# A change to a kernel

A Trainium2 kernel in raw Bass. Each change is traced through the code before it is run; then its result is given, and at the end why.

## The inputs

From the reference program:

~~~python
kernel_name = 'mk_xattn_seq_d4_seqx_r8_57d083'
~~~

The reference program's inputs, by name, type and shape:

~~~text
x: float32 [4, 256, 256]
ctx_2048: float32 [4, 256, 256]
mask_BxS2_bf1: bool [4, 256]
mask_Bx1xSxS2_ff0: float32 [4, 1, 256, 256]
L0_xattn_ln1_scale: float32 [256]
L0_xattn_ln1_offset: float32 [256]
L0_xattn_wq1: float32 [256, 2048]
L0_xattn_bq1: float32 [2048]
L0_xattn_wk1: float32 [256, 2048]
L0_xattn_bk1: float32 [2048]
L0_xattn_wv1: float32 [256, 2048]
L0_xattn_bv1: float32 [2048]
L0_xattn_wo1: float32 [2048, 256]
L0_xattn_bo1: float32 [256]
L0_xattn_bias_k1: float32 [1, 1, 16, 128]
L0_xattn_bias_v1: float32 [1, 1, 16, 128]
L0_xattn_ln2_scale: float32 [256]
L0_xattn_ln2_offset: float32 [256]
L0_xattn_wq2: float32 [256, 2048]
L0_xattn_bq2: float32 [2048]
L0_xattn_wk2: float32 [256, 2048]
L0_xattn_bk2: float32 [2048]
L0_xattn_wv2: float32 [256, 2048]
L0_xattn_bv2: float32 [2048]
L0_xattn_wo2: float32 [2048, 256]
L0_xattn_bo2: float32 [256]
L0_xattn_bias_k2: float32 [1, 1, 16, 128]
L0_xattn_bias_v2: float32 [1, 1, 16, 128]
L0_xattn_ln_mlp_scale: float32 [256]
L0_xattn_ln_mlp_offset: float32 [256]
L0_xattn_w_fc1: float32 [256, 1024]
L0_xattn_b_fc1: float32 [1024]
L0_xattn_w_fc2: float32 [1024, 256]
L0_xattn_b_fc2: float32 [256]
L1_xattn_ln1_w: float32 [256]
L1_xattn_ln1_b: float32 [256]
L1_xattn_ln2_w: float32 [256]
L1_xattn_ln2_b: float32 [256]
L1_xattn_maa_x: float32 [256]
L1_xattn_maa_w1: float32 [256, 160]
L1_xattn_maa_w2: float32 [5, 32, 256]
L1_xattn_maa_stack: float32 [5, 256]
L1_xattn_time_decay: float32 [256]
L1_xattn_decay_w1: float32 [256, 64]
L1_xattn_decay_w2: float32 [64, 256]
L1_xattn_faaaa: float32 [32, 8]
L1_xattn_Wr: float32 [256, 256]
L1_xattn_Wk: float32 [256, 256]
L1_xattn_Wv: float32 [256, 256]
L1_xattn_Wg: float32 [256, 256]
L1_xattn_Wo: float32 [256, 256]
L1_xattn_gn_w: float32 [256]
L1_xattn_gn_b: float32 [256]
L1_xattn_ffn_maa_k: float32 [256]
L1_xattn_ffn_maa_r: float32 [256]
L1_xattn_ffn_Wk: float32 [256, 256]
L1_xattn_ffn_Wr: float32 [256, 256]
L1_xattn_ffn_Wv: float32 [256, 256]
L2_xattn_Wq: float32 [256, 256]
L2_xattn_Wk: float32 [256, 256]
L2_xattn_Wv: float32 [256, 256]
L2_xattn_Wo: float32 [256, 256]
L2_xattn_ln_gamma: float32 [256]
L2_xattn_ln_beta: float32 [256]
L2_xattn_gate: float32 [1]
L3_xattn_Wq: float32 [256, 256]
L3_xattn_bq: float32 [256]
L3_xattn_Wk: float32 [256, 64]
L3_xattn_bk: float32 [64]
L3_xattn_Wv: float32 [256, 64]
L3_xattn_bv: float32 [64]
L3_xattn_Wo: float32 [256, 256]
L3_xattn_bo: float32 [256]
L3_xattn_gamma: float32 [256]
L3_xattn_beta: float32 [256]
~~~

## The kernel

This version passes the check below. Parts that the changes do not touch are left out, as marked.

~~~python
from contextlib import ExitStack
import numpy as np
import concourse.bass as bass
from concourse import mybir
F32 = mybir.dt.float32
F32R = mybir.dt.float32r
U8 = mybir.dt.uint8
ALU = mybir.AluOpType
ACT = mybir.ActivationFunctionType
AX = mybir.AxisListType
P = 128
B, S, D = 4, 256, 256
TOK = B * S
NT = TOK // P
NC = D // P
# ... lines 16 to 19 left out
HALF = TOK // 2
# ... lines 21 to 32 left out
NHV = len(HVECS) * H0 + NF
ROWS = ['L0_xattn_bo1', 'L0_xattn_bo2', 'L0_xattn_b_fc2', 'L3_xattn_bo', 'L3_xattn_gamma', 'L3_xattn_beta']
class Chip:
# ... lines 36 to 44 left out
        self.rows = sb("rows_bc", [P, len(ROWS), D])
# ... lines 46 to 48 left out
    def semaphore(self, name):
        self.semaphores.append(self.nc.alloc_semaphore(name))
# ... lines 51 to 61 left out
class LayerNorm:
    def __init__(self, chip, stack, tag, rows, scale_of, offset_of, eps, hi=None, lo=None, plain=None, bank=0, room=None):
        sb = lambda n, s: stack.enter_context(chip.nc.sbuf_tensor(f"{tag}_{n}", s, F32))
        self.tag, self.chip, self.rows, self.scale_of, self.offset_of, self.eps = tag, chip, rows, scale_of, offset_of, float(eps)
        self.hi, self.lo, self.plain, self.bank, self.ready = hi, lo, plain, bank, None
        self.xn, self.full = room if room else (sb("normed", [P, NT, D]), sb("full", [P, 4, BANK]) if hi is not None else None)
        self.bn, self.mv, self.ve, self.rstd = sb("bn", [P, NT, 6]), sb("mean_var", [P, NT, 2]), sb("var_eps", [P, NT]), sb("rstd", [P, NT])
        self.stats, self.aggr, self.var_ok, self.rstd_ok, self.normed, self.turned, self.full_ok, self.hi_ok = (
            chip.semaphore(f"{tag}_{n}") for n in ("stats", "aggr", "var_ok", "rstd_ok", "normed", "turned", "full_ok", "hi_ok"))
# ... lines 71 to 91 left out
    def normalise(self, dve, h):
# ... lines 93 to 127 left out
def run_layernorm(chip, ln, prefetch=None, turns=(), vector_then=None, scalar_then=None):
    ps = chip.psum
    t_full, t_read = chip.semaphore(f"{ln.tag}_also_turned"), chip.semaphore(f"{ln.tag}_also_read")
    jobs = [(rows, out, n) for rows, out in turns for n in range(4)]
    bank = lambda k: ps[:, (4 + k) % 8, :]
# ... lines 133 to 164 left out
HB = B // 2
HT = HALF // P
# ... lines 167 to 169 left out
def layer0_orders():
# ... lines 171 to 174 left out
    def put(order, behind, *new):
        at = order.index(behind) + 1
        return order[:at] + list(new) + order[at:]
# ... lines 178 to 198 left out
def stage_layer0(chip, d, raw, prefetch):
    nc, ps = chip.nc, chip.psum
# ... lines 201 to 205 left out
    t_bank = lambda g: ps[:, 7, :].rearrange("p (k n) -> p k n", k=4)
# ... lines 207 to 214 left out
    with ExitStack() as st:
        sb = lambda n, s, t=F32: st.enter_context(nc.sbuf_tensor(f"a_{n}", s, t))
        sem = lambda n: chip.semaphore(f"a_{n}")
# ... lines 218 to 229 left out
        one = sb("ones", [P, 2])
# ... lines 231 to 241 left out
        ld = {n: sem(f"ld_w{n}") for n in 'qkvo'}
# ... lines 243 to 251 left out
        R = NHV // 2
# ... lines 253 to 260 left out
        two = lambda ap: ap.rearrange("p (b s) -> p b s", b=HB)
        def later(order, what, steps):
            out, held = [], []
            for s in order:
                out.append(s)
                held = [(t, n - 1) for t, n in held]
                out += [t for t, n in held if n == 0]
                held = [(t, n) for t, n in held if n > 0]
# ... lines 269 to 271 left out
        act_order = lambda order: ['R0' if s == 'S2' else s for s in later(order, 'E', 2) if s == 'S2' or s[0] != 'S']
        dve_order = lambda order: ['R0' if s == 'S2' else s for s in later(later(order, 'M', 1), 'I', 3) if s == 'S2' or s[0] != 'S']
        with nc.Block() as block:
            @block.sync
            def _(sp):
                def weights(n, j):
# ... lines 278 to 290 left out
                    dst = raw[n][:, :, :]
                    if j == LOOPS and n == 'v':
                        dst = dst.rearrange("p c (f n) -> p (c f) n", n=D)
                    sp.dma_start(dst, src).then_inc(ld[n], 16)
                def rows(dst, name, h, done):
                    sp.dma_start(dst[:, h * HT:(h + 1) * HT, :], tiles_of(d[name])[:, h * HT:(h + 1) * HT, :]).then_inc(done, 16)
# ... lines 297 to 311 left out
            def _(pool):
# ... lines 313 to 328 left out
                def cut_half(n, j, c):
# ... lines 330 to 332 left out
                    hi, lo = (whi[n], wlo[n])
                    if n == 'o' and j == LOOPS:
                        pool.wait_ge(acc_full, USE[LOOPS - 1, 'A3'] + 1)
                        hi, lo = w2b_hi, w2b_lo
# ... lines 337 to 583 left out
            def _(dve):
# ... lines 585 to 621 left out
                for i in range(-1, LOOPS + 1):
                    e = event_of(i)
                    t0 = e % 2 * HT
                    for s in dve_order(ORDER[i]):
# ... lines 626 to 707 left out
                        elif k == 'O':
                            rows = slice(half_of(i - 1) * HT + 2 * m, half_of(i - 1) * HT + 2 * m + 2)
                            dve.wait_ge(acc_full, n + 1)
                            dve.tensor_tensor(chip.x[:, rows, :], chip.x[:, rows, :], acc(n).rearrange("p (j n) -> p j n", j=2), ALU.add).then_inc(acc_free, 1)
                        elif k == 'F':
                            j = m + (8 if i == LOOPS else 0)
                            dst = [u_of(a, c, m) for a, c in ((q_hi, k_hi), (q_lo, k_lo))]
# ... lines 715 to 718 left out
                        elif k == 'G':
                            half = m // 2
                            rows = slice(half * HT + 2 * (m % 2), half * HT + 2 * (m % 2) + 2)
# ... lines 722 to 726 left out
KM = 32
# ... lines 728 to 731 left out
def layer1_memory(chip, st, d, raw):
# ... lines 733 to 739 left out
    ld = m['ld']
# ... lines 741 to 756 left out
def stage_rwkv(chip, m, xe, kT, vT, rT, wT, gT, make_ln):
    nc, ps = chip.nc, chip.psum
    w = m['w']
    HP = P // S1
    with ExitStack() as st:
        sb = lambda n, s, t=F32: st.enter_context(nc.sbuf_tensor(f"mix_{n}", s, t))
        sem = lambda n: chip.semaphore(f"mix_{n}")
# ... lines 764 to 766 left out
        scaled = sb("scaled", [P, 2, NC, TOK])
# ... lines 768 to 782 left out
        att, sq = scaled[:, 0], scaled[:, 1]
# ... lines 784 to 787 left out
        BANKS = {'low': (0, 1, 2, 3), 'mw': (4, 5, 6, 7), 'mk': (0, 1, 2, 3), 'd1': (4, 5), 'mv': (6, 7, 0, 1), 'mr': (2, 3, 4, 5),
# ... lines 789 to 791 left out
        bank_of = lambda key: BANKS[key[0]][key[1]]
        turn = {'mw': 'mk', 'mv': 'mr'}
        issue = [key for u in uses if u[0] not in turn.values() for key in [u[:2]] + ([(turn[u[0]], u[1])] if u[0] in turn else [])]
        made = {key: i + 1 for i, key in enumerate(issue)}
# ... lines 796 to 813 left out
        with nc.Block() as block:
            @block.tensor
            def _(pe):
                def begin(key):
                    n, bank = num[key], bank_of(key)
# ... lines 819 to 913 left out
            def _(dve):
# ... lines 915 to 928 left out
                def scale(i, x, n):
# ... lines 930 to 1026 left out
            def _(act):
                for i, (what, n, reader) in enumerate(uses):
# ... lines 1029 to 1034 left out
                    elif what == 'low':
                        dst, src = (lowA[:, half(n)], src) if n < 2 else (lowB[:, half(n)], src[0:KM, :])
# ... lines 1037 to 1066 left out
                for i, n in enumerate(SEQ):
                    act.wait_ge(var_full, i + 1)
                    act.activation(sq[:, n // 2, half(n)], ps[:, 4 + n, :], ACT.Ln, scale=1.0 / S1, bias=epsc[:, :]).then_inc(log_ok, 1)
                for i, n in enumerate(SEQ):
                    act.wait_ge(log_ok, i + 1)
                    act.activation(sq[:, n // 2, half(n)], sq[:, n // 2, half(n)], ACT.Exp, scale=-0.5).then_inc(rstd_ok, 1)
                ln.scalar(act)
def stage_channel_mix(chip, m, xe):
    nc, ps = chip.nc, chip.psum
    w = m['w']
    with ExitStack() as st:
        sb = lambda n, s, t=F32: st.enter_context(nc.sbuf_tensor(f"cm_{n}", s, t))
        sem = lambda n: chip.semaphore(f"cm_{n}")
# ... lines 1080 to 1088 left out
        with nc.Block() as block:
            @block.vector
            def _(dve):
                dve.tensor_copy(xe[:, :, :, 0:1], chip.vecs[:, :, PREV:PREV + B].unsqueeze(3)).then_inc(shifted, 1)
                dve.wait_ge(shifted, 1)
                for c in range(NC):
                    dve.tensor_tensor(sx[:, c, :, :], xe[:, c, :, 0:S], cur(c), ALU.subtract).then_inc(shifted, 1)
                for dst, v in ((xk, 'L1_xattn_ffn_maa_k'), (xr, 'L1_xattn_ffn_maa_r')):
                    for c in range(NC):
                        dve.wait_ge(shifted, c + 2)
                        dve.scalar_tensor_tensor(dst[:, c, :, :], sx[:, c, :, :], chip.vec(v, c), cur(c), ALU.mult, ALU.add).then_inc(mixed, 1)
                for n in range(4):
                    dve.wait_ge(r_ok, n + 1)
                    dve.scalar_tensor_tensor(kk[:, n // 2, half(n)], ps[:, n, :], 0.0, relu[:, n // 2, half(n)], ALU.max, ALU.mult).then_inc(kk_ok, 1)
                for q in range(4):
                    dve.wait_ge(th_ok, q + 1)
                    dve.tensor_scalar(gate[:, 2 * q:2 * q + 2, :], gate[:, 2 * q:2 * q + 2, :], 0.5, 0.5, ALU.mult, ALU.add).then_inc(g_ok, 1)
                for q in range(4):
                    dve.wait_ge(v_full, q + 1)
                    dve.wait_ge(g_ok, q + 1)
                    dve.tensor_tensor(t1[:, 2 * q:2 * q + 2, :], gate[:, 2 * q:2 * q + 2, :], ps[:, q, :].rearrange("p (j n) -> p j n", j=2), ALU.mult).then_inc(t_ok, 1)
# ... lines 1110 to 1112 left out
            def _(act):
# ... lines 1114 to 1116 left out
                for q in range(4):
                    act.wait_ge(r_full, q + 1)
                    act.activation(gate[:, 2 * q:2 * q + 2, :], ps[:, 4 + q, :].rearrange("p (j n) -> p j n", j=2), ACT.Tanh, scale=0.5).then_inc(th_ok, 1)
# ... lines 1120 to 1138 left out
class Small:
    def __init__(self, heads, kv_heads, width, scale, passes):
        self.H, self.KV, self.W, self.scale, self.passes = heads, kv_heads, width, scale, passes
        self.R = 32 // width
        self.G = heads // 4
        self.kv_cols = kv_heads * width
        self.per_chunk = P // (4 * width)
        self.KC = max(1, self.kv_cols // P)
        self.KR = min(P, self.kv_cols)
# ... lines 1148 to 1156 stand in the diff
def first_quad(l, b):
    return b * SMALL[l].G if l == 2 else N2 // 4 + b * SMALL[l].G
def on_scalar(i):
    return i % 4 == 2
def on_scalar_upto(i):
# ... lines 1162 to 1211 stand in the diff
        nonlocal maxima
        while maxima <= min(n, HEADS - 1):
            dve.append(('max', maxima))
            maxima += 1
            for when, what in list(later):
                if maxima > when:
                    dve.append(what)
                    later.remove((when, what))
    later = []
    for kind, p in pe:
        if kind == 'S' and p == 1:
            act.append(('shift', 2))
        if kind == 'T':
            at = p
            act.append(('exp', p))
        if kind == 'A' and p == QUADS - 1:
# ... lines 1228 to 1246 stand in the diff
                        later.append((at + 5, ('final', p[2])))
                    else:
                        dve.append(('final', p[2]))
        if at >= 0 and at < HEADS and (kind == 'T' and at not in behind or kind == 'F'):
            if at % 4 == 3 and at + 3 < HEADS:
# ... lines 1252 to 1267 stand in the diff
        for kind, p in order:
# ... lines 1269 to 1278 stand in the diff
        sem = lambda n: chip.semaphore(f"t_{n}")
        w2 = sb("l2_w", [P, 4, NC, D])
        w3 = {n: sb(f"l3_w{n}", [P, NC, SMALL[3].kv_cols if n in 'kv' else D]) for n in 'qkvo'}
        masks2 = sb("mask2", [P, B, S])
        gate = sb("gate", [P, 1])
        bk3, bv3, nq = sb("l3_bk", [SMALL[3].kv_cols, 1]), sb("l3_bv", [P, SMALL[3].kv_cols]), sb("l3_neg_bq", [P, NC])
        aT, cT, xT = sb("ctx_normed_T", [P, NC, TOK]), sb("ctx_T", [P, NC, TOK]), sb("x_T", [P, NC, HALF])
        qs, ks = sb("q_stack", [P, 2, 8, HALF], F32R), sb("k_stack", [P, 2, 8, HALF], F32R)
        v_ones2 = sb("v_ones", [P, 2, 4, SMALL[2].KV, 32])
        q_hi, q_lo, k_hi, k_lo = (sb(n, [P, NC, HALF], F32R) for n in ("q_hi", "q_lo", "k_hi", "k_lo"))
        ring = sb("sums", [P, 2, 8, S])
# ... lines 1290 to 1293 left out
        mask3 = chip.ctx
        mask8 = pT[:, 7, 0:B * S // 4].bitcast(U8)
        spare = [qs[:, h, 4:8, :].rearrange("p g n -> p (g n)") for h in range(2)]
        selq = {2: spare[0][:, 0:512].rearrange("p (a g j r w) -> p a g j r w", a=2, g=2, j=4, r=2), 3: sb("place_q", [P, 2, 4, 4, 4, 8], F32R)}
        selk = {2: spare[0][:, 512:768].rearrange("p (a g j r w) -> p a g j r w", a=1, g=2, j=4, r=2),
                3: spare[1].rearrange("p (a g j r w) -> p a g j r w", a=2, g=8, j=4, r=4)}
        reused = aT[:, :, :].rearrange("p c n -> p (c n)")
        att, att_T = reused[:, 0:512].rearrange("p (u n) -> p u n", u=2), reused[:, 512:1024]
        y = reused[:, 1024:2048].rearrange("p (a t n) -> p a t n", a=2, t=2)
        flat = lambda ap, t, k: ap.rearrange("p (t h e) -> p t h e", t=t, h=k)
        v_ones = {(2, h): v_ones2[:, h] for h in range(2)}
        v_ones[3, 0] = flat(w2[:, 0:2, :, :].rearrange("p a c n -> p (a c n)"), 4, 8)
        v_ones[3, 1] = flat(masks2[:, :, :].rearrange("p b s -> p (b s)"), 4, 8)
        weight = lambda l, n: w2[:, 'qkvo'.index(n)] if l == 2 else w3[n]
        ld = {n: sem(f"ld_{n}") for n in ('q2', 'k2', 'v2', 'o2', 'mask2', 'gate', 'q3', 'k3', 'v3', 'o3', 'bk3', 'bv3', 'mask3')}
        f_full, act_free, dve_free, hi_ok = sem("piece_full"), sem("piece_read_act"), sem("piece_read_dve"), sem("hi_ok")
        s_full, s_read, shifted, act_shifted, turned, exp_ok, a_done, kept = (
            sem(n) for n in ("scores_full", "scores_read", "shifted", "shifted_act", "turned", "exp_ok", "sums_done", "sums_kept"))
        zeroed, placed, scaled, ones, bo_ok, mask_ok, mask_steps, gate_ok, inv_ok, bias_ok = (
            sem(n) for n in ("zeroed", "placed", "scaled", "ones", "bo_ok", "mask_ok", "mask_steps", "gate_ok", "inv_ok", "bias_ok"))
        stats, aggr, var_ok, rstd_ok, y_ok, z_ok, o_ok, stored = (
            sem(f"fin_{n}") for n in ("stats", "aggr", "var_ok", "rstd_ok", "y_ok", "z_ok", "o_ok", "stored"))
        ln = LayerNorm(chip, st, "ln_ctx", chip.ctx, lambda c: chip.vec('L2_xattn_ln_gamma', c), lambda c: chip.vec('L2_xattn_ln_beta', c),
                       EPS0, room=(pT[:, 0:4, :].rearrange("p k (u n) -> p (k u) n", u=2), None))
# ... lines 1318 to 1325 stand in the diff
                ranks = [rank[who][p] for p in pieces if evictor(p) == who]
                if ranks:
# ... lines 1328 to 1337 stand in the diff
            @block.sync
            def _(sp):
                def whole(dst, name, what):
                    sp.dma_start(dst, d[name].rearrange("(c p) n -> p c n", p=P)).then_inc(ld[what], 16)
                whole(w2[:, 0], 'L2_xattn_Wq_T', 'q2')
                whole(w2[:, 1], 'L2_xattn_Wk_T', 'k2')
                sp.dma_start(mask8, d['mask_BxS2_bf1'].rearrange("(a b) s -> a (b s)", a=1).to_broadcast([P, B * S])).then_inc(ld['mask2'], 16)
                sp.dma_start(gate[:, :], d['L2_xattn_gate'].rearrange("(a n) -> a n", a=1).to_broadcast([P, 1])).then_inc(ld['gate'], 16)
# ... lines 1346 to 1349 left out
                sp.dma_start(bk3[:, :], d['L3_xattn_bk'].rearrange("(n a) -> n a", a=1)).then_inc(ld['bk3'], 16)
                sp.dma_start(bv3[:, :], d['L3_xattn_bv'].rearrange("(a n) -> a n", a=1).to_broadcast([P, SMALL[3].kv_cols])).then_inc(ld['bv3'], 16)
                made(sp, ('CT', 1, 1))
                sp.wait_ge(ln.normed, NT)
                sp.dma_start(mask3[:, :, :], d['mask_Bx1xSxS2_ff0'].rearrange("b a (u p) t -> p (b a u) t", p=P)).then_inc(ld['mask3'], 16)
# ... lines 1355 to 1357 left out
                sp.wait_ge(stored, 16 * B)
            @block.tensor
            def _(pe):
                def project(p, src):
                    kind, l, h, c = p
# ... lines 1363 to 1374 stand in the diff
                            pe.wait_ge(ln.normed, 4 * h + 4)
                        src = {'XT2': chip.x, 'CT': chip.ctx, 'AT': ln.xn}[kind]
                        for t in range(4):
                            mm = pe.transpose(bank[:, t * P:(t + 1) * P], src[:, 4 * h + t, c * P:(c + 1) * P], chip.ident[:, :])
                    elif kind == 'XT3':
                        landed(pe, [('OP', 2, p[1])])
                        for c in range(NC):
                            for u in range(2):
# ... lines 1383 to 1389 stand in the diff
                        _, l, h, c = p
                        landed(pe, [('AT' if l == 2 else 'CT', h, k) for k in range(NC)])
                        mm = project(p, aT if l == 2 else cT)
                    elif kind == 'V':
                        _, l, h, n = p
                        pe.wait_ge(ld[f'v{l}'], 16)
# ... lines 1396 to 1402 left out
                    elif kind in ('SQ', 'SK'):
                        _, l, h, g = p
                        sh = SMALL[l]
# ... lines 1406 to 1419 left out
                    elif kind == 'OT':
                        _, l, b, u, q = p
                        pe.wait_ge(kept, first_quad(l, b) + 4 * q + 4)
# ... lines 1423 to 1430 left out
                    else:
                        _, l, b = p
                        pe.wait_ge(ld[f'o{l}'], 16)
                        landed(pe, [('OB', l, b)])
                        for u in range(2):
                            for c in range(NC):
                                mm = pe.matmul(bank[:, u * D:(u + 1) * D], att_T[:, (2 * u + c) * P:(2 * u + c + 1) * P], weight(l, 'o')[:, c, :], start=c == 0, stop=c == NC - 1)
                    mm.then_inc(f_full, 1)
# ... lines 1439 to 1448 stand in the diff
                    for q in range(2):
                        for k in range(sh.passes):
                            for i in (2 * s, 2 * s + 1):
                                j = i % 4
                                mm = pe.matmul(s_bank(i)[:, q * S:(q + 1) * S], qs[rows(j), b // 2, e // 4, at + q * P:at + (q + 1) * P],
                                               ks[rows(j), b // 2, k * sh.G + e // 4, at:at + S],
# ... lines 1455 to 1464 stand in the diff
                        pe.wait_ge(shifted, i + 1 - on_scalar_upto(i))
                    for t in range(2):
                        for q in range(2):
                            mm = pe.transpose(t_bank(i)[:, t * S + q * P:t * S + (q + 1) * P], sc[:, i % SC, q, t * P:(t + 1) * P], chip.ident[:, :])
# ... lines 1469 to 1490 stand in the diff
                    elif kind == 'T':
                        turn(what)
                    else:
                        sums(what)
            @block.scalar
# ... lines 1496 to 1502 stand in the diff
                        e = act.activation(cT[:, p[2], hc(p[1])], src, ACT.Copy)
                    elif kind == 'AT':
                        e = act.activation(aT[:, p[2], hc(p[1])], src, ACT.Identity, scale=ln.scale_of(p[2]), bias=ln.offset_of(p[2]))
# ... lines 1506 to 1509 left out
                    elif kind in ('SQ', 'SK'):
                        e = act.activation((qs if kind == 'SQ' else ks)[:, p[2], p[3], :], src, ACT.Copy)
                    else:
                        _, l, h, c = p
# ... lines 1514 to 1520 stand in the diff
                            else:
                                act.wait_ge(ld['bk3'], 16)
                            act.activation(dst, src[0:r, :], ACT.Identity, bias=nq[:, c:c + 1] if kind == 'Q' else bk3[:, :]).then_inc(hi_ok, 1)
                        return
                    e.then_inc(act_free, 1)
                def keep(n):
                    l, b, e = head_of(4 * n)
                    if e == 0 and (l, b) not in ((2, 0), (2, 1)):
# ... lines 1529 to 1535 stand in the diff
                        e = act.activation(sc[:, i % SC, q, :], sc[:, i % SC, q, :], ACT.Identity, scale=-1.0, bias=m[:, i % SC, q:q + 1])
                    e.then_inc(act_shifted, 1)
                def exp(i):
# ... lines 1539 to 1541 left out
                    act.activation(pT[:, i % PT, :], t_bank(i), ACT.Exp, scale=1.0 if on_scalar(i) else -1.0).then_inc(exp_ok, 1)
                for kind, what in act_order:
# ... lines 1544 to 1551 left out
                    else:
                        act.wait_ge(ld['gate'], 16)
                        act.activation(gate[:, :], gate[:, :], ACT.Tanh).then_inc(gate_ok, 1)
            @block.vector
# ... lines 1556 to 1568 stand in the diff
                        e.then_inc(dve_free, 1)
                        return
                    made(dve, p)
                    if kind in ('SQ', 'SK'):
                        e = dve.tensor_copy((qs if kind == 'SQ' else ks)[:, p[2], p[3], :], src)
                    elif kind == 'V':
                        _, l, h, n = p
                        if l == 2:
# ... lines 1577 to 1583 stand in the diff
                        _, l, b, u, q = p
                        W = SMALL[l].W
                        heads = src.rearrange("p (h w) -> p h w", w=32)
# ... lines 1587 to 1591 left out
                    else:
                        _, l, b = p
                        two = chip.x[:, 2 * b:2 * b + 2, :]
# ... lines 1595 to 1601 left out
                    e.then_inc(dve_free, 1)
                def maximum(i):
                    l, b, e = head_of(i)
# ... lines 1605 to 1611 stand in the diff
                    for q in range(2):
                        e = dve.tensor_tensor_reduce(sc[:, i % SC, q, :], s_bank(i)[:, q * S:(q + 1) * S], masks2[:, b, :] if l == 2 else mask3[:, 2 * b + q, :],
                                                     1.0, BIG, ALU.add, ALU.min, m[:, i % SC, q:q + 1])
                    e.then_inc(s_read, 1)
                def make_mask():
                    dve.wait_ge(ld['mask2'], 16)
# ... lines 1618 to 1620 left out
                    dve.tensor_scalar(mf, mf, 1.0, -BIG, ALU.subtract, ALU.mult).then_inc(mask_steps, 1)
                    dve.wait_ge(mask_steps, 2)
                    dve.tensor_scalar(mf, mf, BIG, None, ALU.mult).then_inc(mask_steps, 1)
# ... lines 1624 to 1632 left out
                def final(b):
                    dve.wait_ge(rstd_ok, b + 1)
# ... lines 1635 to 1641 stand in the diff
                    elif kind == 'max':
                        maximum(what)
# ... lines 1644 to 1654 left out
            def _(pool):
                ident = lambda n, k, W: chip.ident[:, 0:n * k * W].rearrange("p (g j w) -> p g j w", g=n, w=W)
                zeros = [0]
                def clear(ap):
                    pool.memset(ap, 0.0).then_inc(zeroed, 1)
                    zeros[0] += 1
                def choose2():
                    pool.wait_ge(zeroed, zeros[0])
                    for r in range(2):
                        for g in range(2):
                            pool.tensor_copy(selq[2][:, r % 2, g, :, r, :], ident(2, 4, 16)[:, g]).then_inc(placed, 1)
                            pool.tensor_copy(selk[2][:, 0, g, :, r, :], ident(2, 4, 16)[:, g]).then_inc(placed, 1)
                def choose_keys(r):
                    pool.wait_ge(zeroed, zeros[0])
                    for j in range(4):
                        pool.tensor_copy(selk[3][:, r // 2, :, j, r, :], ident(8, 1, 8)[:, :, 0]).then_inc(placed, 1)
                def choose_queries(r):
                    pool.wait_ge(zeroed, zeros[0])
                    for g in range(4):
                        pool.tensor_copy(selq[3][:, r % 2, g, :, r, :], ident(4, 4, 8)[:, g]).then_inc(placed, 1)
                def set_ones(l, h):
                    W = SMALL[l].W
                    pool.memset(v_ones[l, h][:, :, :, W + 1:32], 0.0)
                    return pool.memset(v_ones[l, h][:, :, :, W:W + 1], 1.0)
# ... lines 1679 to 1681 left out
                def add_bias(b):
                    r = ROWS.index('L3_xattn_bo')
                    made(pool, ('XT3', b))
# ... lines 1685 to 1727 stand in the diff
                        pool.tensor_tensor(sc[:, i % SC, :, :], sc[:, i % SC, :, :],
                                           m[:, i % SC, :].unsqueeze(2).to_broadcast([P, 2, S]), ALU.subtract).then_inc(shifted, 1)
                    extras(i)
                inverse_deviation(B - 1)
def build(nc, d, out):
    with ExitStack() as stack:
        chip = Chip(nc, stack)
        with ExitStack() as l01:
            raw = {n: l01.enter_context(nc.sbuf_tensor(f"w{n}_raw", [P, QUAD, D] if n == 'o' else [P, NC, BANK], F32)) for n in 'qkvo'}
# ... lines 1737 to 1743 left out
            with ExitStack() as l1:
# ... lines 1745 to 1752 left out
                with ExitStack() as seq:
                    sq = lambda n, s: seq.enter_context(nc.sbuf_tensor(n, s, F32))
# ... lines 1755 to 1785 left out
~~~

## The check

Each version is built for the chip and then run in the instruction-level simulator with its race detector on. The run must end, and the outputs must be finite and agree with the reference within bounds. A version can fail by a data race, a semaphore race, a deadlock, NaN or inf, wrong values, a read of memory that it has not written, or a refusal by the build. The simulator fills memory that was never written with NaN and refuses most reads of bytes that still belong to an earlier tile. The race detector takes semaphore waits and drains, with what follows from them, as order. Queue order serves between TensorE's matmuls and transposes, except in the row-tile case below; on another engine it does not order a compute instruction's write after an earlier compute instruction's read, whatever the distance. It also counts as data races, when nothing orders them, two engines on one PSUM bank and 32-partition quadrant, reads included; two matmuls from different row tiles of one tiling mode into one bank and quadrant; and two Pool instructions in which different Q7 cores both read or both write the same 16 partitions, the cores being counted from each operand's start partition. A wait on an engine's compute instruction covers its earlier compute instructions. Most reads of SBUF or PSUM bytes last written under another tensor's name are refused, padding included.

## Change 1, to the kernel above

~~~diff
--- before.py
+++ after.py
@@ -1148,9 +1148,9 @@
 SMALL = {2: Small(16, 16, 16, 16 ** -0.5, 2), 3: Small(32, 8, 8, 1.0 / float(np.sqrt(np.float32(8.0))), 1)}
 BIG = 3e38
 N2, N3 = B * SMALL[2].H, B * SMALL[3].H
+LEAD = 3
 HEADS = N2 + N3
 QUADS = HEADS // 4
-F_BANK = 7
 def head_of(i):
     l, k = (2, i) if i < N2 else (3, i - N2)
     return l, k // SMALL[l].H, k % SMALL[l].H
@@ -1162,50 +1162,50 @@
     return (i + 2) // 4
 def output_pieces(l, b):
     return [('OT', l, b, u, q) for q in range(SMALL[l].G // 4) for u in range(2)] + [('OB', l, b), ('OP', l, b)]
-def slot_pieces(l, h):
-    sh = SMALL[l]
-    return ([('Q', l, h, c) for c in range(NC)] + [('K', l, h, c) for c in range(sh.KC)] + [('V', l, h, n) for n in range(2 if l == 2 else 1)]
-            + [('SQ', l, h, g) for g in range(sh.G)] + [('SK', l, h, g) for g in range(8)])
+def stack_pieces(l, h, g):
+    return [('SQ', l, h, g), ('SK', l, h, g)] + ([('SK', l, h, 4 + g)] if l == 2 else [])
 def last_layers_orders():
-    opening = [('XT2', 0, c) for c in range(NC)] + [('CT', 0, c) for c in range(NC)] + [('Q', 2, 0, c) for c in range(NC)]
-    opening += [('XT2', 1, c) for c in range(NC)] + [('AT', 0, c) for c in range(NC)] + [('K', 2, 0, c) for c in range(NC)]
-    opening += [('SQ', 2, 0, g) for g in range(4)] + [('SK', 2, 0, g) for g in range(8)]
-    second = [('V', 2, 0, 0), ('V', 2, 0, 1), ('AT', 1, 0), ('AT', 1, 1)]
+    opening = [('XT2', 0, c) for c in range(NC)] + [('CT', 0, c) for c in range(NC)] + [('Q', 2, 0, 0)] + [('AT', 0, c) for c in range(NC)]
+    opening += [('Q', 2, 0, 1), ('K', 2, 0, 0)] + stack_pieces(2, 0, 0) + stack_pieces(2, 0, 1)
+    second = [('XT2', 1, 0), ('XT2', 1, 1), ('AT', 1, 0), ('AT', 1, 1), ('K', 2, 0, 1)]
     behind = {}
     def put(at, pieces, step=1):
         for p in pieces:
             assert at not in behind
             behind[at] = p
             at += step
-    put(0, [('CT', 1, c) for c in range(NC)] + [('Q', 2, 1, c) for c in range(NC)] + [('K', 2, 1, c) for c in range(NC)]
-        + [('SQ', 2, 1, g) for g in range(4)] + [('SK', 2, 1, g) for g in range(8)] + [('V', 2, 1, n) for n in range(2)])
-    put(20, output_pieces(2, 0) + [('XT3', 0), ('K', 3, 0, 0)])
-    put(28, [('SK', 3, 0, g) for g in range(7)])
-    put(35, output_pieces(2, 1) + [('XT3', 1), ('SK', 3, 0, 7)] + [('Q', 3, 0, c) for c in range(NC)]
-        + [('SQ', 3, 0, g) for g in range(8)] + [('V', 3, 0, 0)])
-    put(52, output_pieces(2, 2) + [('XT3', 2), ('K', 3, 1, 0)])
-    put(60, [('SK', 3, 1, g) for g in range(7)])
-    put(67, output_pieces(2, 3) + [('XT3', 3)])
-    put(73, [('SK', 3, 1, 7)] + [('Q', 3, 1, c) for c in range(NC)] + [('SQ', 3, 1, g) for g in range(8)] + [('V', 3, 1, 0)], 2)
-    put(99, output_pieces(3, 0), 2)
-    put(131, output_pieces(3, 1), 2)
-    put(163, output_pieces(3, 2), 2)
-    put(179, output_pieces(3, 3)[:2], 2)
+    put(0, stack_pieces(2, 0, 2) + [('V', 2, 0, 0), ('V', 2, 0, 1)] + stack_pieces(2, 0, 3))
+    put(8, [(kind, 2, 1, c) for kind in 'QK' for c in range(NC)] + [('CT', 1, 0), ('CT', 1, 1)] + stack_pieces(2, 1, 0) + stack_pieces(2, 1, 1))
+    put(20, output_pieces(2, 0) + [('XT3', 0)] + stack_pieces(2, 1, 2) + stack_pieces(2, 1, 3) + [('V', 2, 1, 0), ('V', 2, 1, 1)]
+        + [('K', 3, 0, 0), ('SK', 3, 0, 0), ('SK', 3, 0, 1)])
+    put(36, output_pieces(2, 1) + [('XT3', 1), ('Q', 3, 0, 0), ('Q', 3, 0, 1), ('SQ', 3, 0, 0), ('SQ', 3, 0, 1), ('V', 3, 0, 0)]
+        + stack_pieces(3, 0, 2) + stack_pieces(3, 0, 3)[:1])
+    put(51, output_pieces(2, 2) + [('XT3', 2)] + stack_pieces(3, 0, 3)[1:] + [p for g in range(4, 8) for p in stack_pieces(3, 0, g)])
+    put(67, output_pieces(2, 3) + [('XT3', 3), ('K', 3, 1, 0), ('Q', 3, 1, 0), ('Q', 3, 1, 1)]
+        + [p for g in range(8) for p in stack_pieces(3, 1, g)] + [('V', 3, 1, 0)] + output_pieces(3, 0), 2)
+    put(133, output_pieces(3, 1), 3)
+    put(165, output_pieces(3, 2) + output_pieces(3, 3)[:2], 3)
     ending = output_pieces(3, 3)[2:]
-    bank = {p: k % 8 for k, p in enumerate(opening)}
-    bank.update(zip(second, (7, 6, 4, 5)))
-    bank.update({p: F_BANK for p in behind.values()})
-    bank.update(zip(ending, (7, 0, 1, 2)))
-    pe = [('F', p) for p in opening] + [('S', 0), ('S', 1)] + [('F', p) for p in second]
+    pe = [('F', p) for p in opening] + [('S', 0), ('S', 1)] + [('F', p) for p in second] + [('S', 2)]
     for i in range(HEADS):
         pe.append(('T', i))
         if i in behind:
             pe.append(('F', behind[i]))
-        if i % 2 and i // 2 + 2 < HEADS // 2:
-            pe.append(('S', i // 2 + 2))
+        if i % 2 and i // 2 + LEAD < HEADS // 2:
+            pe.append(('S', i // 2 + LEAD))
         if i % 4 == 1 and i > 4:
             pe.append(('A', i // 4 - 1))
     pe += [('A', QUADS - 1)] + [('F', p) for p in ending]
+    bank, earlier, held, ring = {}, {}, {}, 0
+    for kind, p in pe:
+        if kind != 'S':
+            if kind == 'F' and p in opening:
+                b = opening.index(p) % 8
+            else:
+                b = 4 + ring % 4
+                ring += 1
+            bank[kind, p], earlier[kind, p] = b, held.get(b)
+            held[b] = (kind, p)
     act, dve = [], [('statistics', 0), ('statistics', 1), ('normalise', 0)]
     maxima, at = 0, -1
     def max_to(n):
@@ -1228,19 +1228,18 @@
             at = HEADS
             act.append(('keep', p))
         if kind == 'F':
-            if p == ('SQ', 2, 0, 0):
+            if p == ('V', 2, 0, 0):
                 act.append(('gate', 0))
-                dve.append(('mask', 0))
             if evictor(p) == 'act' or p[0] in 'QK':
                 act.append(('E', p))
             if evictor(p) == 'dve':
-                if p[0] == 'V' and p[1:3] == (2, 0):
-                    max_to(1 + p[3])
+                if p == ('K', 2, 0, 1):
+                    max_to(1)
                 elif at >= 0:
-                    max_to(at + 2)
+                    max_to(at + LEAD)
                 dve.append(('E', p))
-                if p == ('Q', 2, 0, 1):
-                    dve.append(('normalise', 1))
+                if p == ('Q', 2, 0, 0):
+                    dve += [('mask', 0), ('normalise', 1)]
                 if p[:2] == ('OP', 3):
                     dve.append(('moments', p[2]))
                     if at < HEADS:
@@ -1252,16 +1251,16 @@
                 act.append(('shift', at + 3))
             if at % 4 == 2 and at > 4:
                 act.append(('keep', at // 4 - 1))
-    return pe, act, dve, bank, behind
+    return pe, act, dve, bank, earlier, behind
 def evictor(p):
     if p[0] in ('XT2', 'XT3', 'CT', 'AT', 'OB'):
         return 'act'
     if p[0] in ('SQ', 'SK'):
-        return 'act' if p[3] % 2 == 0 else 'dve'
+        return 'act' if p[3] % 2 == 0 or p[1:3] == (3, 1) else 'dve'
     return 'dve'
 def layers_2_and_3(chip, d, out):
     nc, ps = chip.nc, chip.psum
-    pe_order, act_order, dve_order, bank_of, behind = last_layers_orders()
+    pe_order, act_order, dve_order, bank_of, earlier, behind = last_layers_orders()
     number = {p: f for f, p in enumerate(p for kind, p in pe_order if kind == 'F')}
     rank = {'act': {}, 'dve': {}}
     for who, order in (('act', act_order), ('dve', dve_order)):
@@ -1269,10 +1268,6 @@
             if kind == 'E' and evictor(p) == who:
                 rank[who][p] = len(rank[who])
     hi_rank = {p: k for k, p in enumerate(p for kind, p in act_order if kind == 'E' and p[0] in 'QK')}
-    at_bank, earlier = {}, {}
-    for p in number:
-        earlier[p] = at_bank.get(bank_of[p])
-        at_bank[bank_of[p]] = p
     position = {p: i for i, p in behind.items()}
     with ExitStack() as st:
         sb = lambda n, s, t=F32: st.enter_context(nc.sbuf_tensor(n, s, t))
@@ -1318,8 +1313,8 @@
         PLACED = {(2, 'SQ'): 8, (2, 'SK'): 8, (3, 'SK'): 8 + 16, (3, 'SQ'): 8 + 32}
         hc = lambda h: slice(h * HALF, (h + 1) * HALF)
         s_bank = lambda i: ps[:, i % 4, :]
-        t_bank = lambda i: ps[:, 4 + i % 2, :]
-        a_bank = ps[:, 6, 0:S]
+        t_bank = lambda i: ps[:, bank_of['T', i], :]
+        a_bank = lambda n: ps[:, bank_of['A', n], 0:S]
         rows = lambda j: slice(32 * j, 32 * j + 32)
         def landed(eng, pieces):
             for who, free in (('act', act_free), ('dve', dve_free)):
@@ -1328,10 +1323,11 @@
                     eng.wait_ge(free, max(ranks) + 1)
         def made(eng, p):
             eng.wait_ge(f_full, number[p] + 1)
-        def scale_and_offset(eng, b):
-            R = ROWS.index('L3_xattn_gamma')
+        R = ROWS.index('L3_xattn_gamma')
+        def scale_norm(eng, b):
             eng.wait_ge(y_ok, 2 * b + 2)
             eng.tensor_tensor(y[:, b % 2, :, :], y[:, b % 2, :, :], chip.rows[:, R:R + 1, :].to_broadcast([P, 2, D]), ALU.mult).then_inc(z_ok, 1)
+        def offset_norm(eng, b):
             eng.wait_ge(z_ok, b + 1)
             eng.tensor_tensor(chip.x[:, 2 * b:2 * b + 2, :], y[:, b % 2, :, :], chip.rows[:, R + 1:R + 2, :].to_broadcast([P, 2, D]), ALU.add).then_inc(o_ok, 1)
         with nc.Block() as block:
@@ -1363,12 +1359,18 @@
                     pe.wait_ge(ld[kind.lower() + str(l)], 16)
                     r = P if kind == 'Q' else SMALL[l].KR
                     for k in range(NC):
-                        mm = pe.matmul(ps[0:r, bank_of[p], :], weight(l, kind.lower())[:, k, c * P:c * P + r], src[:, k, :] if kind == 'Q' else src[:, k, hc(h)], start=k == 0, stop=k == NC - 1)
+                        mm = pe.matmul(ps[0:r, bank_of['F', p], :], weight(l, kind.lower())[:, k, c * P:c * P + r], src[:, k, :] if kind == 'Q' else src[:, k, hc(h)], start=k == 0, stop=k == NC - 1)
                     return mm
+                def bank_read(use):
+                    if earlier[use]:
+                        kind, what = earlier[use]
+                        if kind == 'F':
+                            landed(pe, [what])
+                        else:
+                            pe.wait_ge(exp_ok if kind == 'T' else kept, what + 1)
                 def piece(p):
-                    kind, bank = p[0], ps[:, bank_of[p], :]
-                    if earlier[p]:
-                        landed(pe, [earlier[p]])
+                    kind, bank = p[0], ps[:, bank_of['F', p], :]
+                    bank_read(('F', p))
                     if kind in ('XT2', 'CT', 'AT'):
                         _, h, c = p
                         if kind == 'AT':
@@ -1383,7 +1385,8 @@
                                 mm = pe.transpose(bank[:, (2 * c + u) * P:(2 * c + u + 1) * P], chip.x[:, 2 * p[1] + u, c * P:(c + 1) * P], chip.ident[:, :])
                     elif kind == 'Q':
                         _, l, h, c = p
-                        pe.wait_ge(scaled, l - 1)
+                        if l == 3:
+                            pe.wait_ge(scaled, 1)
                         landed(pe, [('XT2', h, 0), ('XT2', h, 1)] if l == 2 else [('XT3', 2 * h), ('XT3', 2 * h + 1)])
                         mm = project(p, xT)
                     elif kind == 'K':
@@ -1439,10 +1442,11 @@
                 def scores(s):
                     l, b, e = head_of(2 * s)
                     sh = SMALL[l]
-                    if s == 0:
-                        landed(pe, [p for p in number if number[p] < number['V', 2, 0, 0]])
-                    elif e == 0 and b % 2 == 0:
-                        landed(pe, slot_pieces(l, b // 2))
+                    if s < 2:
+                        pieces = [p for (kind, p), bank in bank_of.items() if kind == 'F' and bank < 4]
+                        landed(pe, [max((p for p in pieces if evictor(p) == who), key=number.get) for who in ('act', 'dve')])
+                    if e % 4 == 0 and b % 2 == 0:
+                        landed(pe, stack_pieces(l, b // 2, e // 4))
                     if s >= 2:
                         pe.wait_ge(s_read, 2 * s - 2)
                     at = b % 2 * S
@@ -1455,10 +1459,7 @@
                                                start=k == 0, stop=k == sh.passes - 1, tile_position=(32 * j, 0))
                     mm.then_inc(s_full, 1)
                 def turn(i):
-                    if i < 2:
-                        landed(pe, [('AT', 1, i)])
-                    else:
-                        pe.wait_ge(exp_ok, i - 1)
+                    bank_read(('T', i))
                     if on_scalar(i):
                         pe.wait_ge(act_shifted, on_scalar_upto(i))
                     else:
@@ -1469,22 +1470,20 @@
                     mm.then_inc(turned, 1)
                 def sums(n):
                     l, b, e = head_of(4 * n)
-                    if n == 0:
-                        pe.wait_ge(ones, 1)
-                        landed(pe, [('V', 2, 0, 0), ('V', 2, 0, 1)])
-                    else:
-                        pe.wait_ge(kept, n)
+                    bank_read(('A', n))
+                    if l == 2 and e == 0 and b % 2 == 0:
+                        pe.wait_ge(ones, 1 + b // 2)
+                    if e == 0 and b % 2 == 0:
+                        landed(pe, [('V', l, b // 2, k) for k in range(2 if l == 2 else 1)])
                     pe.wait_ge(exp_ok, 4 * n + 4)
                     for t in range(2):
                         for i in range(4 * n, 4 * n + 4):
                             j = i % 4
-                            mm = pe.matmul(a_bank[rows(j), :], v_ones[l, b // 2][:, b % 2 * 2 + t, (e + j) * SMALL[l].KV // SMALL[l].H, :],
+                            mm = pe.matmul(a_bank(n)[rows(j), :], v_ones[l, b // 2][:, b % 2 * 2 + t, (e + j) * SMALL[l].KV // SMALL[l].H, :],
                                            pT[:, i % PT, t * S:(t + 1) * S], start=t == 0, stop=t == 1, tile_position=(0, 32 * j))
                     mm.then_inc(a_done, 1)
                 for kind, what in pe_order:
                     if kind == 'F':
-                        if what == output_pieces(3, 3)[2]:
-                            pe.wait_ge(s_read, HEADS)
                         piece(what)
                     elif kind == 'S':
                         scores(what)
@@ -1496,7 +1495,7 @@
             def _(act):
                 def evict(p):
                     made(act, p)
-                    kind, src = p[0], ps[:, bank_of[p], :]
+                    kind, src = p[0], ps[:, bank_of['F', p], :]
                     if kind == 'XT2':
                         e = act.activation(xT[:, p[2], :], src, ACT.Copy)
                     elif kind == 'CT':
@@ -1514,7 +1513,7 @@
                         r = P if kind == 'Q' else SMALL[l].KR
                         dst = (q_hi if kind == 'Q' else k_hi)[0:r, c, :]
                         if l == 2:
-                            act.activation(dst, src[0:r, :], ACT.Copy).then_inc(hi_ok, 1)
+                            act.activation(dst, src[0:r, :], ACT.Identity, scale=-SMALL[2].scale if kind == 'Q' else 1.0).then_inc(hi_ok, 1)
                         else:
                             if kind == 'Q':
                                 act.wait_ge(bias_ok, 1)
@@ -1529,7 +1528,7 @@
                         was = (l, b - 2) if b >= 2 else (2, b + 2)
                         made(act, output_pieces(*was)[-3])
                     act.wait_ge(a_done, n + 1)
-                    act.activation(ring[:, b % 2, e // 4, :], a_bank, ACT.Copy).then_inc(kept, 1)
+                    act.activation(ring[:, b % 2, e // 4, :], a_bank(n), ACT.Copy).then_inc(kept, 1)
                 def shift(i):
                     act.wait_ge(s_read, i + 1)
                     for q in range(2):
@@ -1556,13 +1555,15 @@
             def _(dve):
                 inverses = [0]
                 def evict(p):
-                    kind, src = p[0], ps[:, bank_of[p], :]
+                    kind, src = p[0], ps[:, bank_of['F', p], :]
                     if kind in 'QK':
                         _, l, h, c = p
                         r = P if kind == 'Q' else SMALL[l].KR
                         hi, lo = (x[0:r, c, :] for x in ((q_hi, q_lo) if kind == 'Q' else (k_hi, k_lo)))
                         dve.wait_ge(hi_ok, hi_rank[p] + 1)
-                        if l == 2:
+                        if l == 2 and kind == 'Q':
+                            e = dve.scalar_tensor_tensor(lo, src[0:r, :], -SMALL[2].scale, hi.bitcast(F32), ALU.mult, ALU.subtract)
+                        elif l == 2:
                             e = dve.tensor_tensor(lo, src[0:r, :], hi.bitcast(F32), ALU.subtract)
                         else:
                             e = dve.scalar_tensor_tensor(lo, src[0:r, :], nq[:, c:c + 1] if kind == 'Q' else bk3[:, :], hi.bitcast(F32), ALU.add, ALU.subtract)
@@ -1577,7 +1578,7 @@
                             e = dve.tensor_copy(v_ones[l, h][:, 2 * n:2 * n + 2, :, 0:16], src.rearrange("p (t h e) -> p t h e", t=2, e=16))
                         else:
                             dve.wait_ge(ld['bv3'], 16)
-                            dve.wait_ge(ones, 2 + h)
+                            dve.wait_ge(ones, 3 + h)
                             e = dve.tensor_tensor(v_ones[l, h][:, :, :, 0:8], src[:, 0:S].rearrange("p (t h e) -> p t h e", t=4, e=8),
                                                   bv3[:, :].rearrange("p (a h e) -> p a h e", a=1, e=8).to_broadcast([P, 4, 8, 8]), ALU.add)
                     elif kind == 'OT':
@@ -1605,7 +1606,7 @@
                     if i == 0:
                         dve.wait_ge(mask_steps, 3)
                     if i == N2:
-                        dve.wait_ge(mask_ok, 1)
+                        dve.wait_ge(mask_ok, 4)
                     dve.wait_ge(s_full, i // 2 + 1)
                     if i >= SC:
                         dve.wait_ge(turned, i - SC + 1)
@@ -1635,7 +1636,8 @@
                     for j in (2 * b, 2 * b + 1):
                         dve.tensor_scalar(y[:, b % 2, j % 2, :], chip.x[:, j, :], mv[:, j, 0:1], rstd[:, j:j + 1], ALU.subtract, ALU.mult).then_inc(y_ok, 1)
                     if b == B - 1:
-                        scale_and_offset(dve, b)
+                        scale_norm(dve, b)
+                        offset_norm(dve, b)
                 for kind, what in dve_order:
                     if kind == 'E':
                         evict(what)
@@ -1685,43 +1687,44 @@
                     two = chip.x[:, 2 * b:2 * b + 2, :]
                     pool.tensor_tensor(two, two, chip.rows[:, r:r + 1, :].to_broadcast([P, 2, D]), ALU.add).then_inc(bo_ok, 1)
                 def extras(i):
+                    if i == 4:
+                        set_ones(2, 1).then_inc(ones, 1)
+                    if i == 6:
+                        clear(spare[1].bitcast(F32))
                     if i == 8:
                         pool.wait_ge(ld['q3'], 16)
                         pool.tensor_scalar(w3['q'][:, :, :], w3['q'][:, :, :], -SMALL[3].scale, None, ALU.mult).then_inc(scaled, 1)
+                    if i == 10:
                         pool.tensor_scalar(nq[:, :].unsqueeze(2), chip.vecs[:, :, VROWS['L3_xattn_bq']:VROWS['L3_xattn_bq'] + 1], -SMALL[3].scale, None, ALU.mult).then_inc(bias_ok, 1)
-                    if i == 12:
-                        pool.wait_ge(ld['mask3'], 16)
-                        pool.tensor_scalar(mask3[:, 0:4, :], mask3[:, 0:4, :], -1.0, None, ALU.mult)
-                    if i == 14:
-                        pool.tensor_scalar(mask3[:, 4:8, :], mask3[:, 4:8, :], -1.0, None, ALU.mult).then_inc(mask_ok, 1)
-                    if i == position['V', 2, 1, 1] + 3:
-                        made(pool, ('V', 2, 1, 1))
+                        clear(selq[3][:].rearrange("p a g j r w -> p (a g j r w)").bitcast(F32))
+                    for k in range(4):
+                        if i == 12 + 2 * k:
+                            choose_keys(k)
+                        if i == 24 + 2 * k:
+                            choose_queries(k)
+                        if i == 40 + 3 * k:
+                            pool.wait_ge(ld['mask3'], 16)
+                            two = mask3[:, 2 * k:2 * k + 2, :]
+                            pool.tensor_scalar(two, two, -1.0, None, ALU.mult).then_inc(mask_ok, 1)
+                    if i == 33:
+                        made(pool, ('K', 2, 1, 1))
                         set_ones(3, 0).then_inc(ones, 1)
-                    if i == 1:
-                        clear(spare[1].bitcast(F32))
-                        clear(selq[3][:].rearrange("p a g j r w -> p (a g j r w)").bitcast(F32))
-                    for r in range(4):
-                        if i == 2 + r:
-                            choose_keys(r)
-                        if i == 16 + r:
-                            choose_queries(r)
-                    if i == N2:
+                    if i == N2 + 8:
                         pool.wait_ge(s_read, N2)
                         set_ones(3, 1).then_inc(ones, 1)
                     for b in range(B):
-                        if i == position['XT3', b] + 3:
+                        if i == position['XT3', b] + 4:
                             add_bias(b)
-                        if b < B - 1 and i == position['OP', 3, b] + 4:
+                        if b < B - 1 and i == position['OP', 3, b] + 5:
                             inverse_deviation(b)
-                        if b < B - 1 and i == position['OP', 3, b] + 8:
-                            scale_and_offset(pool, b)
+                        if b < B - 1 and i == position['OP', 3, b] + 9:
+                            scale_norm(pool, b)
+                        if b < B - 1 and i == position['OP', 3, b] + 11:
+                            offset_norm(pool, b)
                 clear(spare[0][:, 0:768].bitcast(F32))
                 choose2()
-                pool.wait_ge(ld['q2'], 16)
-                pool.tensor_scalar(w2[:, 0], w2[:, 0], -SMALL[2].scale, None, ALU.mult).then_inc(scaled, 1)
                 ln.gpsimd(pool)
-                set_ones(2, 0)
-                set_ones(2, 1).then_inc(ones, 1)
+                set_ones(2, 0).then_inc(ones, 1)
                 for i in range(HEADS):
                     if not on_scalar(i):
                         pool.wait_ge(s_read, i + 1)
~~~

### Trace

1. Hunks in order.
- Constants: `LEAD = 3` enters, `F_BANK` goes.
- `last_layers_orders`: a new opening, second and `put` tables, with `stack_pieces` interleaving SQ and SK. Score pairs run three ahead. Banks 4 to 7 rotate over F, T and A uses. `earlier` is keyed by use.
- Act/dve orders: gate, mask and normalise places, `max_to(at + LEAD)`.
- `evictor`: every SQ/SK of (3, 1) goes to act.
- Helpers: `t_bank`, `a_bank(n)`, and `scale_norm`/`offset_norm` split apart.
- PE: `bank_read`; `scaled` waited on only for l == 3; new waits in `scores`, `turn` and `sums`.
- Act/dve eviction: the Q scale of layer 2 moves into it. `ones` threshold becomes 3 + h, `mask_ok` becomes 4.
- Pool: `extras` re-timed, the w2 scaling removed.

2. Opening banks. The 15 pieces take k % 8: XT2 0,1; CT 2,3; Q200 4; AT 5,6; Q201 7; K200 0; SQ0 1; SK0 2; SK4 3; SQ1 4; SK1 5; SK5 6. Banks 0 to 3 then pass to scores. For s < 2 the line `landed(pe, [max(...)...])` waits for the last act piece and the last dve piece in banks below 4. Evictions follow PE order, so those cover the earlier ones. S 2 waits `s_read` 2, which frees banks 0 and 1. Closed.

3. Rotation. XT2(1,0) takes 4, XT2(1,1) 5, AT(1,0) 6, AT(1,1) 7, K(2,0,1) 4, T0 5, SQ(2,0,2) 6, T1 7. Each calls `bank_read`, which waits `landed`, `exp_ok` what + 1 or `kept` what + 1. For Q/K pieces act also reads the bank, but dve waits `hi_ok` before its own read, so `dve_free` covers both. Two engines never hold one bank. Closed by `bank_read`.

4. Do the `put` tables collide or starve? From 0: 8 pieces, 0..7. From 8: 12 pieces, 8..19. From 20: 16, to 35. From 36: 13, to 48. From 51: 14, to 64. From 67 step 2: 31 pieces (output_pieces(3, 0) has six), to 127. 133 step 3 ends at 148. 165 step 3 ends at 186. No overlap.
Score pair s = 6 (e = 12) is issued at i = 7 and needs stack (2,0,3), placed at 5, 6, 7 before it. Pair 32 is issued at i = 59, with SQ(3,0,0) at 43. Pair 64 is issued at 123, with the last (3,1) stack at 113. OT(2,0) at 20 needs `kept` 4; quad 3 is kept after T 18. No deadlock appears here.

5. `ones`: set_ones (2,0) gives 1, (2,1) at i = 4 gives 2, (3,0) at 33 gives 3, (3,1) at 72 gives 4. The dve waits of 3 and 4 fit, and `1 + b // 2` in `sums` fits. `mask_ok` gets four increments at 40, 43, 46, 49, and the wait for 4 fits. `placed`: 8 from choose2, 16 keys, 16 queries, matching `PLACED` 24 and 40.

6. Layer 2 Q scale: act writes -0.25 * src to hi, dve writes src * -0.25 - hi to lo. The w2 scaling was removed together with the l == 2 `scaled` wait, and `scaled` 1 now means w3. Scaling by a power of two leaves the arithmetic equal. Operands: one PSUM tensor, one SBUF tensor, legal.

7. Aliases of the stacks. `spare = [qs[:, h, 4:8, :]...]`. `selq[2]` and `selk[2]` lie in qs[:, 0, 4:8]; the last layer 2 stack is at 30 and SQ(3,0,4) is at 57, so those are dead by then. `selk[3]` is all of spare[1], viewed a=2, g=8, j=4, r=4, w=8: 2048 elements, 128 per (a, g). Therefore qs[:, 1, 4] is a=0, g 0..3; qs[:, 1, 5] is a=0, g 4..7; qs[:, 1, 6] is a=1, g 0..3; qs[:, 1, 7] is a=1, g 4..7.
Who writes there? The act line `e = act.activation((qs if kind == 'SQ' else ks)[:, p[2], p[3], :], src, ACT.Copy)` for SQ(3,1,4..7). Who still reads the key matrices? SK(3,1,g). The matmul line of SK is left out, but `choose_keys` fills each g block from identity columns of that key head, for a = 0 and 1, so SK of group g needs blocks (0, g) and (1, g).

8. Order on PE. The before version put all SK(3,1,·) at 60..66 and 73, ahead of any SQ(3,1,·). Now `[p for g in range(8) for p in stack_pieces(3, 1, g)]` gives SQ g at 83 + 4g and SK g at 85 + 4g. SQ4 at 99 overwrites a=0, g 0..3, while SK4 at 101 reads g=4: intact. SQ5 at 103 overwrites a=0, g 4..7, and SK5 at 105 reads (0, 5).

9. Does anything order act's SQ5 write against PE's SK5 read? Act waits only `made(act, SQ5)`, the count of SQ5, which does not include SK5. In the other direction, PE must see `act_free` of SQ5, or what follows from a later compute instruction of act, before SK5. Ring places: SK4 k-4, A24 k-3, T102 k-2, T103 k-1, SQ5 k, T104 k+1, T105 k+2, SK5 k+3. SK5's bank was T103's, so it waits `exp_ok` 104, and act issues exp(103) before E SQ5. T104 waits `kept` 25, and T105 waits `exp_ok` 103; both are earlier on act. T104 and T105 wait `shifted` from Pool, which hangs on `s_read`. The scores between (pair 54, b = 1) skip `landed` and wait for `s_read`, a dve count. The dve maxima wait `s_full` and `turned`. The visible waits do not bring act's SQ5 eviction before SK5, and SK5's read is not before that write either. That is a data race on qs[:, 1, 5].

10. Later pieces: SK6 at 109 and SK7 at 113 read blocks (0, 6) and (0, 7), which hold query values after SQ5's eviction; SQ7 at 111 also takes (1, 7). Even under a kind schedule the keys of batches 2 and 3 in layer 3 would be wrong. These results are finite, and come after SK5.

11. Remaining places. xT is rewritten by XT2(1) after Q(2,0,1) on PE, with `made` covering the read. q_hi is rewritten by Q(2,1) at 8 after SQ(2,0,3) at 5. v_ones[3,0] over w2 q/k is set after `made(pool, ('K', 2, 1, 1))`. Ending pieces now sit in banks 4 to 7, so the dropped `s_read` HEADS wait is not missed.

12. Weighing: one fault is firm, the reuse of spare[1] by SQ(3,1,5) while SK(3,1,5..7) still need `selk[3]`. The unordered pair is met first, at the SQ5 eviction and SK5; wrong values would be its second face. The forecast is a data race between ScalarE's write and TensorE's read.

Verdict before the run: it fails with a data race (chance of passing: 4 in 100).

### Result

The version deadlocked.

~~~text
DeadlockException: Deadlock detected!
simulate(): machine quiescent with 41 timeline(s) still parked — deadlock:
  core 0 I-10814: parked on SemWait { wait: SyncWait { sync_type: semaphore, id: 113, ant_name: Some("t_piece_full"), wait_mode: sem_ge_imm, wait_value: Some(34), wait_reg: None }, receive_overhead_ns: 0 }
  core 0 I-10937: parked on SemWait { wait: SyncWait { sync_type: semaphore, id: 114, ant_name: Some("t_piece_read_act"), wait_mode: sem_ge_imm, wait_value: Some(10), wait_reg: None }, receive_overhead_ns: 12 }
  core 0 I-13842: parked on SemWait { wait: SyncWait { sync_type: semaphore, id: 118, ant_name: Some("t_scores_read"), wait_mode: sem_ge_imm, wait_value: Some(3), wait_reg: None }, receive_overhead_ns: 8 }
[cut]
~~~

## Trying a fix

The list is cut. `t_piece_full` 34 is SyncE waiting for CT(1,1). `t_piece_read_act` 10 is PE at K(2,0,1): its bank 4 waits for act's XT2(1,0) eviction. `t_scores_read` 3 is act's `shift` 2, queued at S 1 before that eviction. Maximum 2 would supply it, but DVE queues only `max_to(1)`, then the K(2,0,1) eviction: a cycle. The changed `max_to(1)` sets it off; scores of pair 1 already stand, so maximum 2 can precede. Two reuse slips remain. Step 7's blocks need all SK(3,1,g) ahead of SQ(3,1,5). V(2,1,n), moved to 31 and 32, likely reads `aT`; `att_T` is its chunk 0, half 1, rewritten by OB(2,0) at 22. Swapping V with CT(1,c) restores that order.

~~~diff
--- before.py
+++ after.py
@@ -1176,6 +1176,6 @@
             at += step
     put(0, stack_pieces(2, 0, 2) + [('V', 2, 0, 0), ('V', 2, 0, 1)] + stack_pieces(2, 0, 3))
-    put(8, [(kind, 2, 1, c) for kind in 'QK' for c in range(NC)] + [('CT', 1, 0), ('CT', 1, 1)] + stack_pieces(2, 1, 0) + stack_pieces(2, 1, 1))
-    put(20, output_pieces(2, 0) + [('XT3', 0)] + stack_pieces(2, 1, 2) + stack_pieces(2, 1, 3) + [('V', 2, 1, 0), ('V', 2, 1, 1)]
+    put(8, [(kind, 2, 1, c) for kind in 'QK' for c in range(NC)] + [('V', 2, 1, 0), ('V', 2, 1, 1)] + stack_pieces(2, 1, 0) + stack_pieces(2, 1, 1))
+    put(20, output_pieces(2, 0) + [('XT3', 0)] + stack_pieces(2, 1, 2) + stack_pieces(2, 1, 3) + [('CT', 1, 0), ('CT', 1, 1)]
         + [('K', 3, 0, 0), ('SK', 3, 0, 0), ('SK', 3, 0, 1)])
     put(36, output_pieces(2, 1) + [('XT3', 1), ('Q', 3, 0, 0), ('Q', 3, 0, 1), ('SQ', 3, 0, 0), ('SQ', 3, 0, 1), ('V', 3, 0, 0)]
@@ -1183,5 +1183,5 @@
     put(51, output_pieces(2, 2) + [('XT3', 2)] + stack_pieces(3, 0, 3)[1:] + [p for g in range(4, 8) for p in stack_pieces(3, 0, g)])
     put(67, output_pieces(2, 3) + [('XT3', 3), ('K', 3, 1, 0), ('Q', 3, 1, 0), ('Q', 3, 1, 1)]
-        + [p for g in range(8) for p in stack_pieces(3, 1, g)] + [('V', 3, 1, 0)] + output_pieces(3, 0), 2)
+        + [(kind, 3, 1, g) for kind in ('SK', 'SQ') for g in range(8)] + [('V', 3, 1, 0)] + output_pieces(3, 0), 2)
     put(133, output_pieces(3, 1), 3)
     put(165, output_pieces(3, 2) + output_pieces(3, 3)[:2], 3)
@@ -1235,5 +1235,5 @@
             if evictor(p) == 'dve':
                 if p == ('K', 2, 0, 1):
-                    max_to(1)
+                    max_to(2)
                 elif at >= 0:
                     max_to(at + LEAD)
~~~

Maximum 2 needs only pair 1, which PE issues before the second pieces, so act passes `shift` 2 and frees bank 4. The swaps keep every table's length: V(2,1,1) sits at 13 before OT(2,0), CT(1,1) at 32 before the mask work at 40, and the last SQ(3,1) at 113 before pair 64 at 123. No memory is added. The risk lies in left-out waits, the size of `SC`, and races over reused buffers that the early deadlock hid. Chance of passing: 77 in 100.

The patched version passed the check.

The run confirms that the start no longer deadlocks and that the patched version passes; it was not run on a chip. `max_to(2)` cures the cycle. The two reorderings were never run alone, so neither is proven, and that V(2,1,n) reads `aT` was a guess at a left-out line. Given up: VectorE's eviction of K(2,0,1) now follows maximum 2. By the printed orders, queueing `shift` 2 behind the second pieces should also break the cycle.

## Why change 1 failed

The deciding rule comes from the code: two in-order streams may not each place the item that the other needs behind their own wait. Before the change, `max_to(1 + p[3])` put maximum 2 right behind the eviction of `V(2,0,0)`, and neither waits on anything that ScalarE issues behind the shift. The Trainium skill's PSUM page calls the ScalarE and VectorE queues strict FIFO, so a chip would hang too.

The trace in hindsight. Step 4 ended with "No deadlock appears here" after checking TensorE's placements and one `kept` count. No step built the `act` and `dve` lists. It was assumed that an operation placed at a TensorE event could still be met after `second` had changed. The printed `if kind == 'S' and p == 1`, `max_to(1)` and `dve.wait_ge(hi_ok, hi_rank[p] + 1)` show the cycle by hand.

Step 3 saw that `hi_ok` makes VectorE follow ScalarE, and used it only to close a bank conflict.

Steps 7 to 10 named a second fault, `SQ(3,1,5)` overwriting `selk[3]` before `SK(3,1,5)`. Their placements recount correctly. No run reached it in the failing version, and the SK matmul is left out, so the race is likely but not run. The patched version issues all `SK` pieces of (3, 1) before any `SQ`. Step 12 wrongly ranked that late fault first.

Step 11 missed the reuse of `aT` by `att_T`. Before the change the V pieces of (2, 1) stood at 18 and 19, ahead of `OT(2,0)` at 20. The V matmul and the OB eviction are left out and no run reached this point unpatched, so wrong values there are likely but not run. The patched version puts those V pieces at 12 and 13.

To carry over. When pieces move in a schedule that also generates the orders of other engines, write out each engine's first entries and follow every wait across them. Check above all an entry tied to an old event, as `('shift', 2)` is here, against the `max_to` calls that must feed it.
